# A change to a kernel

A Trainium2 kernel in Tile for eight cores. Each change is traced through the code before it is run; then its result is given, and at the end why.

## The inputs

From the reference program:

~~~python
kernel_name = 'mk_conv_preact_d2_conv_nchw192_r2_d7508c'
~~~

The reference program's inputs, by name, type and shape, before any split over the cores:

~~~text
x: bfloat16 [8, 96, 48, 48]
L0_conv_in_proj_w: bfloat16 [384, 96]
L0_conv_conv_w: bfloat16 [192, 1, 3, 3]
L0_conv_conv_b: bfloat16 [192]
L0_conv_x_proj_w: bfloat16 [4, 44, 192]
L0_conv_dt_w: bfloat16 [4, 192, 12]
L0_conv_dt_b: bfloat16 [4, 192]
L0_conv_A_logs: bfloat16 [768, 16]
L0_conv_Ds: bfloat16 [768]
L0_conv_ln_w: bfloat16 [192]
L0_conv_ln_b: bfloat16 [192]
L0_conv_out_proj_w: bfloat16 [96, 192]
L1_conv_w_qkv: bfloat16 [288, 96]
L1_conv_w_dw: bfloat16 [288, 1, 3, 3]
L1_conv_w_proj: bfloat16 [96, 96]
~~~

## The kernel

This version passes the check below.

~~~python
import numpy as np
import ml_dtypes
import concourse.bass as bass
from concourse import mybir
from concourse.kernels.custom_comms import mesh
BF = mybir.dt.bfloat16
F32 = mybir.dt.float32
ALU = mybir.AluOpType
AF = mybir.ActivationFunctionType
AX = mybir.AxisListType
NB = 8
C = 96
DI = 192
H = 48
W = 48
L = H * W
TS = L // 8
OWN = DI // 8
HD = 12
SCALE = HD ** -0.5
GROUPS = [list(range(8))]
ALL8 = ("core_a", "core_b", "hbm")
KBASE = {0: 0, 2: 24, 1: 64, 3: 88}
POOL_HC = (3, 8)
AT0 = 9.0
AT1 = 19.9
def input_shard_spec():
    return {
        "L0_conv_dt_w": (None, ALL8, None),
        "L0_conv_dt_b": (None, ALL8),
    }
def _tables():
    bf = ml_dtypes.bfloat16
    mask = np.zeros((8, 96, 2), np.float32)
    mask[1:, :, 0] = 1.0
    mask[:7, :, 1] = 1.0
    ohu = np.zeros((8, 96, 2, 64), np.float32)
    for r in range(8):
        for d in range(OWN):
            c = OWN * r + d
            ohu[r, c % 96, c // 96, d] = 1.0
            ohu[r, c % 96, c // 96, OWN + d] = 1.0
    sel = np.zeros((128, 3, 32), np.float32)
    for p in range(128):
        for g in range(3):
            sel[p, g, 8 * g + p // 16] = 1.0
    gavg = np.zeros((96, 96), np.float32)
    for a in range(96):
        for b in range(96):
            if a // 3 == b // 3:
                gavg[a, b] = 1.0 / 3.0
    nb = np.zeros((128, 128), np.float32)
    for p in range(128):
        for q in range(128):
            if p // 32 == q // 32 and p % 32 < 24 and q % 32 < 24 and (p % 32) // 12 == (q % 32) // 12:
                nb[p, q] = 1.0
    cen = np.zeros((96, 2, 2, 96), np.float32)
    for a in range(2):
        for o in range(2):
            cen[:, a, o, :] = -1.0 / DI
            if a == o:
                cen[:, a, o, :] += np.eye(96)
    seln = np.zeros((8, 96), np.float32)
    for h in range(8):
        seln[h, 12 * h:12 * h + 12] = 1.0
    return dict(mask=mask, ohu=ohu.astype(bf), sel=sel.astype(bf), gavg=gavg,
                nb=nb.astype(bf), cen=cen, seln=seln.astype(bf),
                ident=np.eye(128, dtype=np.float32).astype(bf))
def kernel(tc, ins, outs):
    nc = tc.nc
    out = outs[0]
    x = ins["x"]
    pid = nc.partition_id()
    tab = {k: nc.inline_tensor(v, name="tab_" + k) for k, v in _tables().items()}
    with (
        tc.sbuf_pool(name="wts", bufs=1) as wp,
        tc.sbuf_pool(name="big", bufs=1) as bp,
        tc.tile_pool(name="dram", bufs=2, space=bass.MemoryType.DRAM) as dp,
        tc.psum_pool(name="ps", bufs=1) as pp,
    ):
        def work():
            return pp.tile([128, 512], F32, name="wk", tag="wk", bufs=2)
        def load(name, shape, src, dt=BF, eng=None):
            t = wp.tile(shape, dt, name=name)
            (eng or nc.sync).dma_start(out=t[:], in_=src)
            return t
        xo = bp.tile([96, L], BF, name="xo", tag="xxall", bufs=2)
        nc.sync.dma_start(out=xo[:], in_=x[bass.ds(pid, 1), :, :, :].rearrange("o c h w -> c (o h w)"))
        xs = wp.tile([96, 8, 8, 48], BF, name="xs")
        xr = x[:, :, :, :].rearrange("b c h w -> c b h w")
        nc.scalar.dma_start(out=xs[:, :, 1:7, :], in_=xr[:, :, bass.ds(pid * 6, 6), :])
        nc.scalar.dma_start(out=xs[:, :, 0:1, :], in_=xr[:, :, bass.ds((pid * 6 + 47) % 48, 1), :])
        nc.scalar.dma_start(out=xs[:, :, 7:8, :], in_=xr[:, :, bass.ds((pid * 6 + 6) % 48, 1), :])
        gavg = load("gavg", [96, 96], tab["gavg"][:, :], F32)
        mask = load("mask", [96, 1, 2], tab["mask"][bass.ds(pid, 1), :, :].rearrange("o c m -> c o m"), F32)
        ident = load("ident", [128, 128], tab["ident"][:, :])
        inw = load("inw", [96, 4, 96], ins["L0_conv_in_proj_w"][:, :].rearrange("(a o) c -> o a c", a=4))
        cw = load("cw", [96, 2, 9], ins["L0_conv_conv_w"][:, :, :, :].rearrange("(a o) i u v -> o a (i u v)", a=2))
        cb16 = load("cb16", [96, 2], ins["L0_conv_conv_b"][:].rearrange("(a o) -> o a", a=2))
        xpw = ins["L0_conv_x_proj_w"]
        xpB = wp.tile([128, 192], BF, name="xpB")
        for i, k in enumerate((0, 2, 1, 3)):
            nc.gpsimd.dma_start(out=xpB[32 * i:32 * i + 32, :], in_=xpw[k, 12:44, :])
        xpd = load("xpd", [12, 4, 192], xpw[:, 0:12, :].rearrange("k r c -> r k c"), eng=nc.gpsimd)
        dtT = load("dtT", [12, 4, OWN], ins["L0_conv_dt_w"][:, :, :].rearrange("k d r -> r k d"), eng=nc.gpsimd)
        dtb16 = wp.tile([128, 1], BF, name="dtb16")
        nc.vector.memset(dtb16[:], 0.0)
        for k in range(4):
            nc.gpsimd.dma_start(out=dtb16[KBASE[k]:KBASE[k] + OWN, :], in_=ins["L0_conv_dt_b"][k, :].unsqueeze(1))
        al16 = wp.tile([128, 4, 3], BF, name="al16")
        alv = ins["L0_conv_A_logs"][:, :].rearrange("(k d) n -> k (d n)", k=4)
        for k in range(4):
            nc.gpsimd.dma_start(out=al16[:, k, :], in_=alv[k, bass.ds(pid * (OWN * 16), OWN * 16)].rearrange("(g p) -> p g", g=3))
        ds16 = wp.tile([96, 2, 4], BF, name="ds16")
        dsv = ins["L0_conv_Ds"][:].rearrange("(k a c) -> c a k", k=4, a=2)
        for a in range(2):
            nc.gpsimd.dma_start(out=ds16[:, a, :], in_=dsv[:, a, :])
        lnw16 = load("lnw16", [96, 2], ins["L0_conv_ln_w"][:].rearrange("(a c) -> c a", a=2), eng=nc.gpsimd)
        lnb16 = load("lnb16", [96, 2], ins["L0_conv_ln_b"][:].rearrange("(a c) -> c a", a=2), eng=nc.gpsimd)
        ohu = load("ohu", [96, 2, 64], tab["ohu"][bass.ds(pid, 1), :, :, :].rearrange("o c a m -> c (o a) m"))
        sel = load("sel", [128, 3, 32], tab["sel"][:, :, :])
        opw = load("opw", [96, 192], ins["L0_conv_out_proj_w"][:, :], eng=nc.gpsimd)
        wq = wp.tile([64, 96], BF, name="wq")
        dwq = wp.tile([64, 9], BF, name="dwq")
        nc.vector.memset(wq[:], 0.0)
        nc.vector.memset(dwq[:], 0.0)
        for i, r in enumerate((0, 12, 32)):
            nc.gpsimd.dma_start(out=wq[r:r + 12, :], in_=ins["L1_conv_w_qkv"][bass.ds(pid * 12 + 96 * i, 12), :])
            nc.gpsimd.dma_start(out=dwq[r:r + 12, :], in_=ins["L1_conv_w_dw"][:, :, :, :].rearrange("o i u v -> o (i u v)")[bass.ds(pid * 12 + 96 * i, 12), :])
        wpr = load("wpr", [96, 96], ins["L1_conv_w_proj"][:, :], eng=nc.gpsimd)
        nb = load("nb", [128, 128], tab["nb"][:, :])
        cen = load("cen", [96, 2, 2, 96], tab["cen"][:, :, :, :], F32)
        cenb = wp.tile([96, 2, 2, 96], BF, name="cenb")
        nc.vector.tensor_copy(cenb[:], cen[:])
        seln = load("seln", [8, 96], tab["seln"][:, :])
        def const(name, val, p=128):
            t = wp.tile([p, 1], F32, name=name)
            nc.vector.memset(t[:], val)
            return t
        eps5 = const("eps5", 1e-5)
        ln20 = const("ln20", 10.0 * float(np.log(2.0)))
        nshift = const("nshift", -SCALE)
        ones96 = wp.tile([96, 96], BF, name="ones96")
        nc.vector.memset(ones96[:], 1.0)
        def gn_coeffs(mv, ab, tagp):
            e2 = bp.tile([96, 2], F32, name="gne", tag="gne", bufs=2)
            nc.vector.tensor_mul(e2[:, 1:2], mv[:, 0:1], mv[:, 0:1])
            nc.vector.tensor_add(e2[:, 1:2], e2[:, 1:2], mv[:, 1:2])
            nc.vector.tensor_copy(e2[:, 0:1], mv[:, 0:1])
            ps = work()
            nc.tensor.matmul(ps[0:96, 0:2], gavg[:], e2[:], start=True, stop=True)
            g = bp.tile([96, 4], F32, name="gng", tag="gng", bufs=2)
            nc.vector.tensor_copy(g[:, 0:2], ps[0:96, 0:2])
            nc.vector.tensor_mul(g[:, 2:3], g[:, 0:1], g[:, 0:1])
            nc.vector.tensor_sub(g[:, 3:4], g[:, 1:2], g[:, 2:3])
            nc.scalar.activation(g[:, 3:4], g[:, 3:4], AF.Ln, bias=eps5[0:96, :])
            nc.scalar.activation(ab[:, 0:1], g[:, 3:4], AF.Exp, scale=-0.5)
            nc.vector.scalar_tensor_tensor(ab[:, 1:2], g[:, 0:1], -1.0, ab[:, 0:1], ALU.mult, ALU.mult)
        nc.scalar.preload_act_table_set("natural_log_exp_and_others")
        st = bp.tile([96, 5, 6], F32, name="st1")
        for i in range(5):
            nc.vector.bn_stats(st[:, i, :], xo[:, 512 * i:min(512 * i + 512, L)])
        mv1 = bp.tile([96, 2], F32, name="mv1")
        nc.vector.bn_aggr(mv1[:], st[:])
        ab1 = bp.tile([96, 2], F32, name="ab1")
        gn_coeffs(mv1, ab1, "x")
        abg = wp.tile([96, 8, 2], F32, name="abg")
        mesh.tile_mesh_allgather_device(tc, abg[:], ab1[:], "R P F -> S P R F", replica_groups=GROUPS, stream="y")
        abm = wp.tile([96, 2, 8, 2], F32, name="abm")
        for e in range(2):
            nc.vector.tensor_scalar_mul(abm[:, e, :, :], abg[:], mask[:, 0, e:e + 1])
        W1T = wp.tile([96, 9, 2, 96], BF, name="W1T")
        t9 = bp.tile([96, 2, 9, 96], BF, name="t9", tag="xxall", bufs=2)
        for a in range(2):
            nc.vector.tensor_tensor(
                t9[:, a, :, :], inw[:, a, :].unsqueeze(1).to_broadcast([96, 9, 96]),
                cw[:, a, :].unsqueeze(2).to_broadcast([96, 9, 96]), ALU.mult)
        def transposes(dst2d, srcs, copy_eng):
            n = len(srcs)
            for i0 in range(0, n, 8):
                m = min(8, n - i0)
                ps = pp.tile([128, 8, 128], BF, name="tp", tag="wk", bufs=2)
                wmax = 0
                for j in range(m):
                    s = srcs[i0 + j]
                    r, cc = s.shape[0], s.shape[1]
                    wmax = r
                    nc.tensor.transpose(ps[0:cc, j, 0:r], s, ident[0:r, 0:r])
                copy_eng(dst2d[:, i0 * wmax:(i0 + m) * wmax].rearrange("p (m r) -> p m r", m=m), ps[0:96, 0:m, 0:wmax])
        def acopy(o, i):
            nc.scalar.activation(o, i, AF.Copy)
        def vcopy(o, i):
            nc.vector.tensor_copy(o, i)
        transposes(W1T[:].rearrange("p t a o -> p (t a o)"), [t9[:, a, t, :] for t in range(9) for a in range(2)], acopy)
        WzT = wp.tile([96, 2, 96], BF, name="WzT")
        transposes(WzT[:].rearrange("p a o -> p (a o)"), [inw[:, 2 + a, :] for a in range(2)], vcopy)
        cb = wp.tile([96, 2], F32, name="cb")
        nc.vector.tensor_copy(cb[:], cb16[:])
        WBC = wp.tile([96, 2, 128], BF, name="WBC")
        transposes(WBC[:].rearrange("p a o -> p (a o)"), [xpB[:, 96 * a:96 * a + 96] for a in range(2)], vcopy)
        Wdt = wp.tile([96, 2, 2, 64], BF, name="Wdt")
        nc.vector.memset(Wdt[:], 0.0)
        psd = work()
        for a in range(2):
            for o in range(2):
                for j in range(2):
                    k = o + 2 * j
                    col = (a * 2 + o) * 48 + 24 * j
                    nc.tensor.matmul(psd[0:96, col:col + 24], xpd[:, k, 96 * a:96 * a + 96], dtT[:, k, :], start=True, stop=True)
        nc.vector.tensor_copy(Wdt[:, :, :, 0:48], psd[0:96, 0:192].rearrange("p (a o m) -> p a o m", a=2, o=2))
        dtb = wp.tile([128, 1], F32, name="dtb")
        nc.vector.tensor_copy(dtb[:], dtb16[:])
        Acol = wp.tile([128, 4, 3], F32, name="Acol")
        nc.scalar.activation(Acol[:], al16[:], AF.Exp)
        nc.vector.tensor_scalar_mul(Acol[:], Acol[:], -1.0)
        dsum = wp.tile([96, 2], F32, name="dsum")
        nc.vector.tensor_reduce(dsum[:], ds16[:], axis=AX.X, op=ALU.add)
        Wsk = wp.tile([96, 2, 32], BF, name="Wsk")
        nc.vector.memset(Wsk[:], 0.0)
        for a in range(2):
            nc.vector.tensor_scalar_mul(Wsk[:, a, 0:24], ohu[:, a, 0:24], dsum[:, a:a + 1])
        lnw = wp.tile([96, 2], F32, name="lnw")
        lnb = wp.tile([96, 2], F32, name="lnb")
        nc.vector.tensor_copy(lnw[:], lnw16[:])
        nc.vector.tensor_copy(lnb[:], lnb16[:])
        WoT = wp.tile([96, 2, 96], BF, name="WoT")
        transposes(WoT[:].rearrange("p a o -> p (a o)"), [opw[:, 96 * a:96 * a + 96] for a in range(2)], vcopy)
        WqT = wp.tile([96, 9, 64], BF, name="WqT")
        t9q = bp.tile([64, 9, 96], BF, name="t9q", tag="xxall", bufs=2)
        nc.vector.tensor_tensor(t9q[:], wq[:].unsqueeze(1).to_broadcast([64, 9, 96]),
                                dwq[:].unsqueeze(2).to_broadcast([64, 9, 96]), ALU.mult)
        transposes(WqT[:].rearrange("p t o -> p (t o)"), [t9q[:, t, :] for t in range(9)], vcopy)
        WpT = wp.tile([96, 96], BF, name="WpT")
        transposes(WpT[:], [wpr[:]], vcopy)
        xnp = [wp.tile([96, 8, 52], BF, name=f"xnp{i}") for i in range(2)]
        pad2 = [wp.tile([96, 50, 52], BF, name=f"pad2{i}") for i in range(1)]
        vaug = [wp.tile([128, 18, 32], BF, name=f"vaug{i}") for i in range(2)]
        nc.gpsimd.memset(pad2[0][:], 0.0)
        qq = wp.tile([64, L], BF, name="qq")
        kk = wp.tile([64, L], BF, name="kk")
        nc.vector.memset(qq[:], -1.0)
        nc.vector.memset(kk[:], 1.0)
        for i in range(2):
            nc.gpsimd.memset(xnp[i][:], 0.0)
            nc.gpsimd.memset(vaug[i][:], 0.0)
            nc.gpsimd.memset(vaug[i][:, :, 12:13], 1.0)
        units = []
        def at(t, fn, *args):
            units.append((t, len(units), fn, args))
        S = [dict() for _ in range(NB)]
        def stage1(b):
            D = S[b]
            xp = xnp[b % 2]
            nc.vector.tensor_scalar(xp[:, 1:7, 2:50], xs[:, b, 1:7, :], abg[:, b, 0:1], abg[:, b, 1:2], ALU.mult, ALU.add)
            nc.vector.tensor_scalar(xp[:, 0, 2:50], xs[:, b, 0, :], abm[:, 0, b, 0:1], abm[:, 0, b, 1:2], ALU.mult, ALU.add)
            nc.vector.tensor_scalar(xp[:, 7, 2:50], xs[:, b, 7, :], abm[:, 1, b, 0:1], abm[:, 1, b, 1:2], ALU.mult, ALU.add)
            xxs = bp.tile([96, 2, 288], BF, name="xxs", tag="xxs", bufs=2)
            z1 = bp.tile([96, 2, 288], BF, name="z1", tag="z1", bufs=4)
            D["z1"] = z1
            for a in range(2):
                ps = work()
                for t in range(9):
                    dy, dx = t // 3, t % 3
                    nc.tensor.matmul(ps[0:96, 0:288], W1T[:, t, a, :], xp[:, dy:dy + 6, 1 + dx:49 + dx], start=t == 0, stop=t == 8)
                nc.scalar.activation(xxs[:, a, :], ps[0:96, 0:288], AF.Gelu, bias=cb[:, a:a + 1])
            for a in range(2):
                ps = work()
                nc.tensor.matmul(ps[0:96, 0:288], WzT[:, a, :], xp[:, 1:7, 2:50], start=True, stop=True)
                nc.scalar.activation(z1[:, a, :], ps[0:96, 0:288], AF.Gelu)
            xxall = bp.tile([96, 8, 576], BF, name="xxall", tag="xxall", bufs=2)
            mesh.tile_mesh_allgather_device(tc, xxall[:], xxs[:].rearrange("p a f -> p (a f)"), "R P F -> S P R F", replica_groups=GROUPS, stream="y")
            D["xxall"] = xxall
        def prep_mm(b, lo, hi, c):
            xxall = S[b]["xxall"]
            whv = xxall[:].rearrange("p t (a h w) -> p a w t h", a=2, h=6)
            ps = work()
            for a in range(2):
                nc.tensor.matmul(ps[0:64, 0:288], lo(a), xxall[:, c, 288 * a:288 * a + 288], start=a == 0, stop=a == 1)
                nc.tensor.matmul(ps[64:128, 0:288], hi(a), whv[:, a, 6 * c:6 * c + 6], start=a == 0, stop=a == 1)
            return ps
        def prep_delta(b, c):
            if c == 0:
                S[b]["delta"] = bp.tile([128, L], BF, name="delta", tag="delta", bufs=2)
            ps = prep_mm(b, lambda a: Wdt[:, a, 0, :], lambda a: Wdt[:, a, 1, :], c)
            nc.scalar.activation(S[b]["delta"][:, 288 * c:288 * c + 288], ps[:, 0:288], AF.Softplus, bias=dtb[:])
        def prep_bc(b, c):
            if c == 0:
                S[b]["bcd"] = dp.tile([128, L], BF, name="bcd")
            if c % 2 == 0:
                S[b]["bcs"] = bp.tile([128, 576], BF, name="bcs", tag="bcs", bufs=2)
            ps = prep_mm(b, lambda a: WBC[:, a, 0:64], lambda a: WBC[:, a, 64:128], c)
            nc.scalar.activation(S[b]["bcs"][:, 288 * (c % 2):288 * (c % 2) + 288], ps[:, 0:288], AF.Copy)
            if c % 2 == 1:
                nc.sync.dma_start(out=S[b]["bcd"][:, 288 * c - 288:288 * c + 288], in_=S[b]["bcs"][:])
        def prep_u(b, c):
            if c == 0:
                S[b]["du"] = bp.tile([128, L], BF, name="du", tag="du", bufs=2)
            ps = prep_mm(b, lambda a: ohu[:, a, :], lambda a: ohu[:, a, :], c)
            sl = slice(288 * c, 288 * c + 288)
            nc.vector.tensor_tensor(S[b]["du"][:, sl], S[b]["delta"][:, sl], ps[:, 0:288], ALU.mult)
        BCOFF = {0: 0, 2: 32, 1: 64, 3: 96}
        ORD = (0, 2, 1, 3)
        def ymm(b, c, lhsT, rhs, first, last):
            g = c % 4
            nc.tensor.matmul(S[b]["y"][32 * g:32 * g + 32, c // 4, 0:288], lhsT, rhs, start=first, stop=last, tile_position=(0, 32 * g))
        def scan_skip(b):
            S[b]["y"] = pp.tile([128, 2, 512], F32, name="y", tag="y", bufs=1)
            for a in range(2):
                for c in range(8):
                    ymm(b, c, Wsk[:, a, :], S[b]["xxall"][:, c, 288 * a:288 * a + 288], a == 0, False)
        def scan_load(b, i):
            D = S[b]
            k, g = ORD[i // 3], i % 3
            if g == 0:
                o = BCOFF[k]
                D["B", k] = bp.tile([128, L], BF, name="Br", tag="Br", bufs=2)
                D["C", k] = bp.tile([128, L], BF, name="Cr", tag="Cr", bufs=2)
                nc.sync.dma_start(out=D["B", k][:], in_=D["bcd"][o:o + 16, :].unsqueeze(0).to_broadcast([8, 16, L]))
                nc.sync.dma_start(out=D["C", k][:], in_=D["bcd"][o + 16:o + 32, :].unsqueeze(0).to_broadcast([8, 16, L]))
            r0 = KBASE[k] + 8 * g
            D["dr", i] = bp.tile([128, L], BF, name="dr", tag="dr", bufs=2)
            D["ur", i] = bp.tile([128, L], BF, name="ur", tag="ur", bufs=2)
            nc.sync.dma_start(out=D["dr", i][:], in_=D["delta"][r0:r0 + 8, :].unsqueeze(1).to_broadcast([8, 16, L]))
            nc.sync.dma_start(out=D["ur", i][:], in_=D["du"][r0:r0 + 8, :].unsqueeze(1).to_broadcast([8, 16, L]))
        def scan_pre(b, i):
            D = S[b]
            k, g = ORD[i // 3], i % 3
            D["dA", i] = bp.tile([128, L], F32, name="dA", tag="dA", bufs=3)
            nc.scalar.activation(D["dA", i][:], D["dr", i][:], AF.Exp, scale=Acol[:, k, g:g + 1])
            D["dB", i] = bp.tile([128, L], BF, name="dB", tag="dB", bufs=3)
            nc.gpsimd.tensor_tensor(D["dB", i][:], D["ur", i][:], D["B", k][:], ALU.mult)
        def scan_tile(b, i):
            D = S[b]
            k, g = ORD[i // 3], i % 3
            dA, dB = D["dA", i], D["dB", i]
            h = bp.tile([128, L], BF, name="h", tag="h", bufs=2)
            if k < 2:
                nc.vector.tensor_tensor_scan(h[:], dA[:], dB[:], 0.0, ALU.mult, ALU.add)
            else:
                nc.vector.tensor_tensor_scan(h[:, ::-1], dA[:, ::-1], dB[:, ::-1], 0.0, ALU.mult, ALU.add)
            eng = nc.gpsimd if i in POOL_HC else nc.vector
            eng.tensor_tensor(h[:], h[:], D["C", k][:], ALU.mult)
            hv = h[:].rearrange("p (w h) -> p h w", w=48)
            for c in range(8):
                rhs = h[:, 288 * c:288 * c + 288] if k % 2 == 0 else hv[:, 6 * c:6 * c + 6, :]
                ymm(b, c, sel[:, g, :], rhs, False, i == 11)
        def scan_out(b):
            ysb = bp.tile([128, 2, 288], BF, name="ysb", tag="ysb", bufs=1)
            nc.vector.tensor_copy(ysb[:], S[b]["y"][:, :, 0:288])
            yd = dp.tile([8, OWN, 288], BF, name="yd")
            for a in range(4):
                nc.sync.dma_start(out=yd[:].rearrange("(e a) d f -> a d e f", a=4)[a], in_=ysb[32 * a:32 * a + 24, :, :])
            yr = dp.tile([8, OWN, 288], BF, name="yr")
            mesh.tile_mesh_alltoall_device(tc, yr[:].flatten(), yd[:].flatten(), "R (S c) -> S (R c)", replica_groups=GROUPS, stream="y")
            yin = bp.tile([96, 2, 288], BF, name="yin", tag="yin", bufs=1)
            nc.sync.dma_start(out=yin[:], in_=yr[:].rearrange("(a s) p f -> (s p) a f", a=2))
            S[b]["yin"] = yin
        def mid_ln1(b):
            D = S[b]
            yin = D["yin"]
            D["cy"] = bp.tile([96, 2, 288], BF, name="cy", tag="cy", bufs=1)
            csq = bp.tile([96, 2, 288], BF, name="csq", tag="csq", bufs=1)
            for o in range(2):
                ps = work()
                for a in range(2):
                    nc.tensor.matmul(ps[0:96, 0:288], cenb[:, a, o, :], yin[:, a, :], start=a == 0, stop=a == 1)
                nc.vector.tensor_copy(D["cy"][:, o, :], ps[0:96, 0:288])
                nc.scalar.activation(csq[:, o, :], ps[0:96, 0:288], AF.Square)
            ps = work()
            for a in range(2):
                nc.tensor.matmul(ps[0:96, 0:288], ones96[:], csq[:, a, :], start=a == 0, stop=a == 1)
            D["var"] = bp.tile([96, 288], F32, name="var", tag="var", bufs=1)
            nc.scalar.activation(D["var"][:], ps[0:96, 0:288], AF.Ln, scale=1.0 / DI, bias=eps5[0:96, :])
        def mid_ln2(b):
            D = S[b]
            rst = bp.tile([96, 288], BF, name="rst", tag="rst", bufs=1)
            nc.scalar.activation(rst[:], D["var"][:], AF.Exp, scale=-0.5)
            t = bp.tile([96, 2, 288], BF, name="lt", tag="lt", bufs=1)
            nc.vector.tensor_tensor(t[:], D["cy"][:], rst[:].unsqueeze(1).to_broadcast([96, 2, 288]), ALU.mult)
            for a in range(2):
                nc.vector.tensor_scalar(t[:, a, :], t[:, a, :], lnw[:, a:a + 1], lnb[:, a:a + 1], ALU.mult, ALU.add)
            nc.vector.tensor_mul(t[:], t[:], D["z1"][:])
            ps2 = work()
            for a in range(2):
                nc.tensor.matmul(ps2[0:96, 0:288], WoT[:, a, :], t[:, a, :], start=a == 0, stop=a == 1)
            x1 = bp.tile([96, 288], F32, name="x1", tag="x1", bufs=2)
            D["x1"] = x1
            nc.vector.tensor_tensor(x1[:], ps2[0:96, 0:288], xs[:, b, 1:7, :].rearrange("p h w -> p (h w)"), ALU.add)
            x1b = bp.tile([96, 300], BF, name="x1b", tag="x1b", bufs=1)
            nc.vector.tensor_copy(x1b[:, 0:288], x1[:])
            st1b = bp.tile([96, 6], F32, name="st1b", tag="st1b", bufs=1)
            nc.vector.bn_stats(st1b[:], x1[:])
            nc.vector.tensor_copy(x1b[:, 288:294], st1b[:])
            nc.vector.tensor_tensor(x1b[:, 294:300], st1b[:], x1b[:, 288:294], ALU.subtract)
            D["x1all"] = bp.tile([96, 8, 300], BF, name="x1all", tag="oall", bufs=2)
            mesh.tile_mesh_allgather_device(tc, D["x1all"][:], x1b[:], "R P F -> S P R F", replica_groups=GROUPS, stream="y")
        def mid_gn(b):
            x1all = S[b]["x1all"]
            mv = bp.tile([96, 2], F32, name="mv", tag="mv", bufs=1)
            st2 = bp.tile([96, 8, 6], F32, name="st2", tag="st2", bufs=1)
            nc.vector.tensor_tensor(st2[:], x1all[:, :, 288:294], x1all[:, :, 294:300], ALU.add)
            nc.vector.bn_aggr(mv[:], st2[:])
            ab = bp.tile([96, 2], F32, name="ab2", tag="ab2", bufs=2)
            gn_coeffs(mv, ab, "m")
            nc.vector.tensor_scalar(
                pad2[0][:, 1:49, 2:50].rearrange("p (t h) w -> p t h w", t=8),
                x1all[:, :, 0:288].rearrange("p t (h w) -> p t h w", h=6),
                ab[:, 0:1], ab[:, 1:2], ALU.mult, ALU.add)
        def mid_conv(b, hh, o):
            D = S[b]
            key = ("qkr", "vr")[o]
            if hh == 0:
                D[key] = bp.tile([128, 576], BF, name=key, tag=key, bufs=1)
            ps = work()
            for tt in range(9):
                dy, dx = tt // 3, tt % 3
                for g in range(4):
                    r0 = 12 * g + 6 * hh
                    nc.tensor.matmul(ps[32 * g:32 * g + 32, 0:288], WqT[:, tt, 32 * o:32 * o + 32], pad2[0][:, r0 + dy:r0 + dy + 6, 1 + dx:49 + dx],
                                     start=tt == 0, stop=tt == 8, tile_position=(0, 32 * g))
            nc.scalar.activation(D[key][:, 288 * hh:288 * hh + 288], ps[:, 0:288], AF.Copy)
        def mid_n1(b):
            D = S[b]
            sq = bp.tile([128, 576], BF, name="sq", tag="sq", bufs=1)
            nc.vector.tensor_mul(sq[:], D["qkr"][:], D["qkr"][:])
            D["ss"] = bp.tile([128, 576], F32, name="ss", tag="ss", bufs=1)
            for hh in range(2):
                sl = slice(288 * hh, 288 * hh + 288)
                ps = work()
                nc.tensor.matmul(ps[:, 0:288], nb[:], sq[:, sl], start=True, stop=True)
                nc.vector.tensor_scalar_max(D["ss"][:, sl], ps[:, 0:288], 1e-24)
            nc.scalar.activation(D["ss"][:], D["ss"][:], AF.Ln, scale=float(2 ** 20))
        def mid_n2(b):
            D = S[b]
            rs = bp.tile([128, 576], BF, name="rs", tag="rs", bufs=1)
            nc.scalar.activation(rs[:], D["ss"][:], AF.Exp, scale=-0.5, bias=ln20[:])
            qkn = bp.tile([128, 576], BF, name="qkn", tag="qkn", bufs=1)
            nc.vector.tensor_mul(qkn[:], D["qkr"][:], rs[:])
            qkd = dp.tile([128, 576], BF, name="qkd")
            nc.sync.dma_start(out=qkd[:], in_=qkn[:])
            qkv4 = qkd[:].rearrange("(g c) f -> c g f", g=4)
            for r in (0, 32):
                nc.sync.dma_start(out=kk[r:r + 12, 0:2048].rearrange("p (g f) -> p g f", g=4), in_=qkv4[12:24, :, 0:512])
                nc.sync.dma_start(out=qq[r:r + 12, :].rearrange("p (g f) -> p g f", g=4), in_=qkv4[0:12, :, :])
                nc.sync.dma_start(out=kk[r:r + 12, 2048:2304].rearrange("p (g f) -> p g f", g=4), in_=qkv4[12:24, :, 512:576])
        def mid_v(b):
            D = S[b]
            vr, va = D["vr"], vaug[b % 2]
            psv = pp.tile([128, 5, 4, 32], BF, name="psv", tag="wk", bufs=2)
            for i in range(4):
                nc.tensor.transpose(psv[:, i, :, :].rearrange("p g c -> p (g c)"), vr[:, 128 * i:128 * i + 128], ident[:])
            nc.tensor.transpose(psv[0:64, 4, :, :].rearrange("p g c -> p (g c)"), vr[:, 512:576], ident[:])
            nc.tensor.transpose(psv[64:128, 4, :, :].rearrange("p g c -> p (g c)"), vr[:, 512:576], ident[:])
            nc.vector.tensor_copy(va[:, 0:16, 0:12].rearrange("p (g i) c -> p g i c", i=4), psv[:, 0:4, :, 0:12].rearrange("p i g c -> p g i c"))
            for e in range(2):
                nc.vector.tensor_copy(va[64 * e:64 * e + 64, 16:18, 0:12], psv[64 * e:64 * e + 64, 4, e::2, 0:12])
            D["va"] = va
        def s_mm(b, s, r, mt, q0, w, o=0):
            D = S[b]
            nc.tensor.matmul(s[:, o:o + w], kk[32 * r:32 * r + 13, 128 * mt:128 * mt + 128], qq[32 * r:32 * r + 13, q0:q0 + w],
                             start=True, stop=True, tile_position=(32 * r, 0))
        def s_exp(s):
            e = bp.tile([128, 512], BF, name="e", tag="e", bufs=4)
            nc.scalar.activation(e[:], s[:], AF.Exp, scale=SCALE)
            return e
        def s_tile():
            return pp.tile([128, 512], F32, name="s", tag="s", bufs=3)
        def attn_a(b, mt, c0):
            D = S[b]
            if mt == 0 and c0 == 0:
                D["avd"] = dp.tile([13, L], BF, name="avd")
                D["av"] = pp.tile([128, 512], F32, name="av", tag="av", bufs=1)
            ss = [s_tile() for _ in range(2)]
            for r in range(2):
                s_mm(b, ss[r], r, mt, 512 * (c0 + r), 512)
            es = [s_exp(s) for s in ss]
            for r in range(2):
                c = c0 + r
                for g in range(4):
                    nc.tensor.matmul(D["av"][32 * g:32 * g + 32, 128 * c:128 * c + 128], D["va"][:, mt, :], es[r][:, 128 * g:128 * g + 128],
                                     start=mt == 0 and c == 0, stop=mt == 17 and c == 3, tile_position=(0, 32 * g))
            if mt == 17 and c0 == 2:
                avs = bp.tile([128, 512], BF, name="avs", tag="avs", bufs=2)
                nc.vector.tensor_copy(avs[:], D["av"][:])
                for g in range(4):
                    nc.sync.dma_start(out=D["avd"][:, 0:2048].rearrange("p (c g f) -> p g c f", c=4, g=4)[:, g],
                                      in_=avs[32 * g:32 * g + 13, :].rearrange("p (c f) -> p c f", c=4))
        def attn_b(b, m0):
            D = S[b]
            if m0 == 0:
                D["av"] = pp.tile([128, 512], F32, name="av", tag="av", bufs=1)
            ms = [m for m in (m0, m0 + 2) if m < 18]
            ss = [s_tile() for _ in ms]
            for i in range(2):
                for r, m in enumerate(ms):
                    s_mm(b, ss[r], r, m + i, 2048, 256, 256 * i)
            es = [s_exp(s) for s in ss]
            for r, m in enumerate(ms):
                for i in range(2):
                    for g in range(4):
                        nc.tensor.matmul(D["av"][32 * g:32 * g + 32, 0:64], D["va"][:, m + i, :], es[r][:, 256 * i + 64 * g:256 * i + 64 * g + 64],
                                         start=m + i == 0, stop=m + i == 17, tile_position=(0, 32 * g))
            if m0 == 16:
                avs = bp.tile([128, 512], BF, name="avs", tag="avs", bufs=2)
                nc.vector.tensor_copy(avs[:, 0:64], D["av"][:, 0:64])
                for g in range(4):
                    nc.sync.dma_start(out=D["avd"][:, 2048 + 64 * g:2112 + 64 * g], in_=avs[32 * g:32 * g + 13, 0:64])
        def final1(b):
            D = S[b]
            avr = dp.tile([104, 288], BF, name="avr")
            mesh.tile_mesh_alltoall_device(tc, avr[:], D["avd"][:], "R p (S f) -> S (R p) f", replica_groups=GROUPS, stream="a")
            D["ai"] = bp.tile([96, 288], BF, name="ai", tag="ai", bufs=1)
            D["den"] = bp.tile([8, 288], BF, name="den", tag="den", bufs=1)
            av3 = avr[:].rearrange("(r p) f -> r p f", r=8)
            nc.sync.dma_start(out=D["den"][:], in_=av3[:, 12, :])
            nc.sync.dma_start(out=D["ai"][:], in_=av3[:, 0:12, :])
        def final2(b):
            D = S[b]
            rd = bp.tile([8, 288], F32, name="rd", tag="rd", bufs=1)
            nc.scalar.activation(rd[:], D["den"][:], AF.Ln)
            rdb = bp.tile([8, 288], BF, name="rdb", tag="rdb", bufs=1)
            nc.scalar.activation(rdb[:], rd[:], AF.Exp, scale=-1.0)
            ps = work()
            nc.tensor.matmul(ps[0:96, 0:288], seln[:], rdb[:], start=True, stop=True)
            ao = bp.tile([96, 288], BF, name="ao", tag="ao", bufs=1)
            nc.vector.tensor_tensor(ao[:], D["ai"][:], ps[0:96, 0:288], ALU.mult)
            ps2 = work()
            nc.tensor.matmul(ps2[0:96, 0:288], WpT[:], ao[:], start=True, stop=True)
            ob = bp.tile([96, 288], BF, name="ob", tag="ob", bufs=1)
            nc.vector.tensor_tensor(ob[:], ps2[0:96, 0:288], D["x1"][:], ALU.add)
            oall = bp.tile([96, 8, 288], BF, name="oall", tag="oall", bufs=2)
            mesh.tile_mesh_allgather_device(tc, oall[:], ob[:], "R P F -> S P R F", replica_groups=GROUPS, stream="a")
            nc.sync.dma_start(out=out[b, :, :, :].rearrange("c h w -> c (h w)"), in_=oall[:].rearrange("p t f -> p (t f)"))
        def nle():
            nc.scalar.preload_act_table_set("natural_log_exp_and_others")
        for b in range(NB):
            t = 12.0 * b
            at(t - 23.72, stage1, b)
            for c in range(8):
                at(t - 11.7, prep_delta, b, c)
            at(t - 11.69, nle)
            for c in range(8):
                at(t - 11.5 + 0.15 * c, prep_bc, b, c)
                at(t - 11.5 + 0.15 * c + 0.01, prep_u, b, c)
            at(t - 0.1, scan_skip, b)
            for i in range(12):
                at(t + i - 3, scan_load, b, i)
                at(t + i - 2, scan_pre, b, i)
                at(t + i, scan_tile, b, i)
            at(t + 11.5, scan_out, b)
            m = t + 12.0
            at(m + 2.0, mid_ln1, b)
            at(m + 2.6, mid_ln2, b)
            at(m + 4.6, mid_gn, b)
            for o in range(2):
                for hh in range(2):
                    at(m + 5.6 + 0.3 * (2 * o + hh), mid_conv, b, hh, o)
            at(m + 6.8, mid_n1, b)
            at(m + 7.8, mid_n2, b)
            at(m + 7.9, mid_v, b)
            n = 0
            for mt in range(18):
                for c in (0, 2):
                    at(m + AT0 + (AT1 - AT0) * n / 41.0, attn_a, b, mt, c)
                    n += 1
            for m0 in range(0, 18, 4):
                at(m + AT0 + (AT1 - AT0) * n / 41.0, attn_b, b, m0)
                n += 1
            at(m + AT1 + 0.05, final1, b)
            at(m + AT1 + 1.5, final2, b)
        with tc.manual_schedule(engines={mybir.EngineType.Activation}):
            for t, _, fn, args in sorted(units, key=lambda u: (u[0], u[1])):
                fn(*args)
~~~

## The check

Each version is built for the chip and then run in the instruction-level simulator with its race detector on. The run must end, and the outputs must be finite and agree with the reference within bounds. A version can fail by a data race, a semaphore race, a deadlock, NaN or inf, wrong values, a read of memory that it has not written, or a refusal by the build. The simulator fills memory that was never written with NaN and refuses most reads of bytes that still belong to an earlier tile. Tile gives a tile its slot at its first write; tiles of one tag take their slots in the order in which the code first writes them, while other ready work may be reordered; a deadlock over slots is found when the kernel is built.

## Change 1, to the kernel above

~~~diff
--- before.py
+++ after.py
@@ -296,8 +296,9 @@
             if c == 0:
                 S[b]["du"] = bp.tile([128, L], BF, name="du", tag="du", bufs=2)
             ps = prep_mm(b, lambda a: ohu[:, a, :], lambda a: ohu[:, a, :], c)
-            sl = slice(288 * c, 288 * c + 288)
-            nc.vector.tensor_tensor(S[b]["du"][:, sl], S[b]["delta"][:, sl], ps[:, 0:288], ALU.mult)
+            nc.scalar.activation(S[b]["du"][:, 288 * c:288 * c + 288], ps[:, 0:288], AF.Copy)
+        def prep_du(b):
+            nc.vector.tensor_tensor(S[b]["du"][:], S[b]["delta"][:], S[b]["du"][:], ALU.mult)
         BCOFF = {0: 0, 2: 32, 1: 64, 3: 96}
         ORD = (0, 2, 1, 3)
         def ymm(b, c, lhsT, rhs, first, last):
@@ -333,11 +334,16 @@
             D = S[b]
             k, g = ORD[i // 3], i % 3
             dA, dB = D["dA", i], D["dB", i]
-            h = bp.tile([128, L], BF, name="h", tag="h", bufs=2)
+            h = bp.tile([128, L], BF, name="h", tag="h", bufs=3)
             if k < 2:
                 nc.vector.tensor_tensor_scan(h[:], dA[:], dB[:], 0.0, ALU.mult, ALU.add)
             else:
                 nc.vector.tensor_tensor_scan(h[:, ::-1], dA[:, ::-1], dB[:, ::-1], 0.0, ALU.mult, ALU.add)
+            D["h", i] = h
+        def scan_hc(b, i):
+            D = S[b]
+            k, g = ORD[i // 3], i % 3
+            h = D["h", i]
             eng = nc.gpsimd if i in POOL_HC else nc.vector
             eng.tensor_tensor(h[:], h[:], D["C", k][:], ALU.mult)
             hv = h[:].rearrange("p (w h) -> p h w", w=48)
@@ -392,7 +398,7 @@
             nc.vector.bn_stats(st1b[:], x1[:])
             nc.vector.tensor_copy(x1b[:, 288:294], st1b[:])
             nc.vector.tensor_tensor(x1b[:, 294:300], st1b[:], x1b[:, 288:294], ALU.subtract)
-            D["x1all"] = bp.tile([96, 8, 300], BF, name="x1all", tag="oall", bufs=2)
+            D["x1all"] = bp.tile([96, 8, 300], BF, name="x1all", tag="oall", bufs=1)
             mesh.tile_mesh_allgather_device(tc, D["x1all"][:], x1b[:], "R P F -> S P R F", replica_groups=GROUPS, stream="y")
         def mid_gn(b):
             x1all = S[b]["x1all"]
@@ -528,7 +534,7 @@
             nc.tensor.matmul(ps2[0:96, 0:288], WpT[:], ao[:], start=True, stop=True)
             ob = bp.tile([96, 288], BF, name="ob", tag="ob", bufs=1)
             nc.vector.tensor_tensor(ob[:], ps2[0:96, 0:288], D["x1"][:], ALU.add)
-            oall = bp.tile([96, 8, 288], BF, name="oall", tag="oall", bufs=2)
+            oall = bp.tile([96, 8, 288], BF, name="oall", tag="oall", bufs=1)
             mesh.tile_mesh_allgather_device(tc, oall[:], ob[:], "R P F -> S P R F", replica_groups=GROUPS, stream="a")
             nc.sync.dma_start(out=out[b, :, :, :].rearrange("c h w -> c (h w)"), in_=oall[:].rearrange("p t f -> p (t f)"))
         def nle():
@@ -540,13 +546,15 @@
                 at(t - 11.7, prep_delta, b, c)
             at(t - 11.69, nle)
             for c in range(8):
-                at(t - 11.5 + 0.15 * c, prep_bc, b, c)
-                at(t - 11.5 + 0.15 * c + 0.01, prep_u, b, c)
+                at(t - 11.3 + 0.5 * c, prep_u, b, c)
+                at(t - 11.05 + 0.5 * c, prep_bc, b, c)
+            at(t - 6.6, prep_du, b)
             at(t - 0.1, scan_skip, b)
             for i in range(12):
                 at(t + i - 3, scan_load, b, i)
                 at(t + i - 2, scan_pre, b, i)
                 at(t + i, scan_tile, b, i)
+                at(t + i + (0.9 if i in POOL_HC else 0.0), scan_hc, b, i)
             at(t + 11.5, scan_out, b)
             m = t + 12.0
             at(m + 2.0, mid_ln1, b)
~~~

### Trace

1. The hunks in order.
 - `prep_u` copies the one-hot PSUM result into `du` with `nc.scalar.activation(..., AF.Copy)`. The new `prep_du` multiplies `delta` by `du`, in place over `[128, L]`.
 - Tag `h` goes from 2 to 3 slots. `scan_tile` stores `D["h", i]`, and the new `scan_hc` does the product with C and the `ymm` calls.
 - Tag `oall` goes from 2 slots to 1 at both users, `x1all` and `oall`.
 - The timetable spreads `prep_u` and `prep_bc` over t-11.3 to t-7.55, adds `prep_du` at t-6.6, and places `scan_hc` at t+i, or at t+i+0.9 for i = 3 and 8.

2. Values and operands of `prep_u`. `ohu` is one-hot and `xxall` is bf16, so each PSUM element is one bf16 value or 0. Storing it as bf16 therefore loses nothing, and the later product has the same two factors as before. The Trainium skill (PSUM) lets ScalarE read PSUM, and the output is SBUF. In `prep_du` all three operands are bf16 SBUF tiles starting at partition 0, so the two inputs share a quadrant. Rows 48-63 and 112-127 of `du` are written too, because `ps[0:64]` and `ps[64:128]` are both filled.

3. Could the in-place `prep_du` read elements it has already overwritten? Output and second input are the same elements in the same order. The skill's VectorE page says `tensor_tensor` reaches only 2x_1P, so there is no second port starting half-way. Each element is read before its own write.

4. Who writes `du` before it is read? For b = 0, `prep_u` c = 0..7 runs at -11.3, -10.8, ..., -7.8, covering columns 0 to 2303. `prep_delta` fills `delta` at -11.7. `prep_du` comes at -6.6, and the first `scan_load` at -3. For b = 3 (t = 36) these are 24.7 to 28.2, 29.4 and 33; for b = 7 (t = 84) they are 72.7 to 76.2, 77.4 and 81. Code order always gives write, multiply, load, and Tile tracks the ACT to DVE to DMA dependencies on the tile.

5. Can ACT, held to program order by `manual_schedule`, block on the `du` slot? `du` has two slots. `du`(b) is first written at t-11.3 and needs `du`(b-2), last read by `scan_load(b-2, 11)` at t-24+8 = t-16. That load needs the `ur` slot of tile 9, freed by `scan_pre(b-2, 9)` at t-17. All of it precedes the ACT copy in code, so there is no cycle.

6. The later `prep_bc` c = 7 is at t-11.05+3.5 = t-7.55. `bcd` is read first by `scan_load(b, 0)` at t-3. `bcd`(b-2) is last read at t-24+6 = t-18. `bcs` is made at even c and sent at odd c. No two batches interleave these pairs, since the `prep_bc` window is 3.5 long and the batch period is 12. `xxall`(b) is now read until t-7.55, but `scan_skip` already held it until t-0.1. `xxall`(b+2) arrives at t+24-23.72 = t+0.28, after that.

7. `work()` has two slots under tag `wk`. `prep_u` and `prep_bc` take one each, consumed by an ACT copy in the same unit. Other units falling in between also finish their `wk` tiles inside the unit, so no tile is held across units. ACT functions between are Copy, Exp, Ln and the like, with table loads placed by the back end as the skill's ScalarE page says.

8. The split scan. At i = 0 `scan_tile` and `scan_hc` share time t, and the unit number puts the scan first. At i = 3 the scan is at t+3 and `scan_hc` at t+3.9, before tile 4 at t+4. At i = 8 they are t+8 and t+8.9, and at i = 11 both are t+11. So at most one `h` waits for its product in code order, and three slots suffice.

9. Does the delayed i = 8 product lose its C tile? `Cr` has two slots. Group 2 (i = 6..8) loads at t+3, and its slot passes to the next batch's group 0 at t+12-3 = t+9. `scan_hc(b, 8)` is at t+8.9, just before. The i = 3 product reads group 1, whose slot passes on at t+6, after `scan_hc(5)` at t+5. Group 0's slot passes at t+3, after t+2. Closed by the 0.9 rather than a larger delay.

10. The `y` accumulation. `scan_skip` at t-0.1 issues `first` for a = 0 only. The `ymm` groups follow for i = 0, ..., 3 (t+3.9), ..., 8 (t+8.9), ..., 11 (t+11, stop). `scan_out` copies at t+11.5, and the next `scan_skip` is at t+11.9. The order of i is unchanged, so no start flag falls between groups. GpSimd touches only SBUF in `scan_hc`. Its `h` input comes from VectorE, and PE reads its output; both are tracked.

11. One slot for `oall`. With m = t+12, writes in code order are `x1all`(b+1) at m+14.6, last read by `mid_gn(b+1)` at m+16.6; `oall`(b) at m+21.4, read by its output DMA in that unit; `x1all`(b+2) at m+26.6. At the start, `x1all`(0) is read by 16.6 and `x1all`(1) is written at 26.6. At the end, `oall`(6) is at 105.4 and `oall`(7) at 117.4. Uses never nest, so the build has no slot cycle.

12. Across cores, the slot now passes between stream "a" and stream "y". Could a peer's write land before the local release? The gather is a write of the local tile, so its readiness must follow the release of the earlier tile, as with two slots, where the same tag already mixed both. Every core runs the same order, so no core waits on another's later use. The body of `tile_mesh_allgather_device` is left out.

13. Space. `h` grows by 2304*2 = 4608 bytes per partition. Tag `oall` is sized by `x1all`, 8*300*2 = 4800 bytes, and loses one such slot. The net is -192 bytes, both sizes multiples of 32.

14. No fault was found. The riskiest new access is the single `oall` slot handed between two collective streams, closed by `mid_gn(b+1)` at m+16.6, `final2(b)` at m+21.4 and `mid_ln2(b+2)` at m+26.6. Next is `Cr` at t+8.9 against t+9. The forecast is a pass, with the unprinted collective as the remaining doubt.

Verdict before the run: it passes the check (chance of passing: 84 in 100).

### Result

The version passed the check.

## Why change 1 passed

A near version was refused by the build:

~~~text
ValueError: Not enough space for pool "big" with 172.96875 kb per partition, max_allocated=0 in MemoryType.SB. There was 169 kb per partition left
Pool allocated at kernel.py:85
~~~

From that version to this one:

~~~diff
--- before.py
+++ after.py
@@ -399,5 +399,5 @@
             nc.vector.tensor_copy(x1b[:, 288:294], st1b[:])
             nc.vector.tensor_tensor(x1b[:, 294:300], st1b[:], x1b[:, 288:294], ALU.subtract)
-            D["x1all"] = bp.tile([96, 8, 300], BF, name="x1all", tag="oall", bufs=2)
+            D["x1all"] = bp.tile([96, 8, 300], BF, name="x1all", tag="oall", bufs=1)
             mesh.tile_mesh_allgather_device(tc, D["x1all"][:], x1b[:], "R P F -> S P R F", replica_groups=GROUPS, stream="y")
         def mid_gn(b):
@@ -535,5 +535,5 @@
             ob = bp.tile([96, 288], BF, name="ob", tag="ob", bufs=1)
             nc.vector.tensor_tensor(ob[:], ps2[0:96, 0:288], D["x1"][:], ALU.add)
-            oall = bp.tile([96, 8, 288], BF, name="oall", tag="oall", bufs=2)
+            oall = bp.tile([96, 8, 288], BF, name="oall", tag="oall", bufs=1)
             mesh.tile_mesh_allgather_device(tc, oall[:], ob[:], "R P F -> S P R F", replica_groups=GROUPS, stream="a")
             nc.sync.dma_start(out=out[b, :, :, :].rearrange("c h w -> c (h w)"), in_=oall[:].rearrange("p t f -> p (t f)"))
~~~

The tightest place is SBUF space. `tag="h", bufs=3` adds one [128, 2304] bf16 slot, 2304*2 = 4608 bytes (4.5 KiB) per partition, to pool `big`.

The near version has that slot too and differs only in `tag="oall", bufs=2` for `x1all` and `oall`. The build refused it at 172.96875 KiB with 169 KiB left, an excess of 3.96875 KiB. Tag `oall` is sized by its larger tile, `x1all`, at 8*300*2 = 4800 bytes (4.6875 KiB). Setting both users to `bufs=1` brings the pool to 168.28125 KiB, which leaves 0.71875 KiB. The limit comes from the message; that tiles of one tag share slots sized to the largest comes from Tile's rules.

The single slot must then be free of a cycle. With m = t+12, `x1all`(b+1) is written at m+14.6 and last read by `mid_gn` at m+16.6. `oall`(b) is gathered and sent out within `final2` at m+21.4, and `x1all`(b+2) follows at m+26.6. No use spans the next first write.

The later products are also in time: `scan_hc` for i = 8 runs at t+8.9, before the `Cr` slot is refilled at t+9, and `prep_du` at t-6.6 follows the last `prep_u` at t-7.8 and precedes the first `scan_load` at t-3.

The trace in hindsight. The forecast was right. Step 13 decided it: +4608 bytes for `h`, -4800 for `oall`, net -192. The near version's message confirms it: without the `oall` cut the pool stands 3.96875 KiB over, and with it 168.28125 KiB fits in 169. Step 11 supplies the other half, that one slot serves both users in turn; its times recount correctly.



Step 12 rested on the left-out body of `tile_mesh_allgather_device` and inferred that a peer's write waits for the local release. The pass settles that doubt for the simulator only; a run on a chip is not run. Step 14 ranked only accesses, with the slot hand-over first, and did not rank the space, though space is where the near version broke.

To carry over. When a change adds a slot to one tag and pays for it by cutting another, add up both in bytes using the largest tile of each tag. Then, where the cut leaves one slot, follow the cut tag's users in code order to see that none is still read when the next is first written.
